# Transformer block: gated linear attention, cross-attention and a feed-forward layer

A Trainium2 kernel in raw Bass, and a series of changes to it. Each change is traced through the code, then its result is given.

The kernel runs a set-up block and then three phases, `gla_phase`, `attention_phase` and `ffn_phase`, each a block in which several engines run their own instruction streams. In `gla_phase` a software pipeline walks `GROUPS` = 16 groups of two batches: `steps` unrolls the first and last steps, runs the middle ones in a dynamic loop, and `there` guards each stage by its group index. A stage for group n = g + 1 projects gates and queries into PSUM, clamps them into `pre`, and turns them into decays, while stages for g, g - 1 and g - 2 finish earlier groups. Inside a phase the engines are ordered by counting semaphores: in most cases a producer adds one per group and a consumer waits for the group index plus one. `after` waits only when the required count is above zero or is a loop value, and `apart` adds one to the semaphore `passed`.

## The inputs

The reference program's inputs, by name, type and shape:

~~~text
x: float32 [32, 112, 256]
ctx_512: float32 [32, 375, 128]
L0_attn_W_in: float32 [768, 256]
L0_attn_W_out: float32 [256, 256]
L0_attn_W_g1: float32 [128, 256]
L0_attn_W_g2: float32 [256, 128]
L0_attn_ln_w: float32 [256]
L0_xattn_Wq: float32 [256, 256]
L0_xattn_bq: float32 [256]
L0_xattn_Wk: float32 [128, 256]
L0_xattn_bk: float32 [256]
L0_xattn_Wv: float32 [128, 256]
L0_xattn_bv: float32 [256]
L0_xattn_Wo: float32 [256, 256]
L0_xattn_bo: float32 [256]
L0_ffn_W1: float32 [1024, 256]
L0_ffn_b1: float32 [1024]
L0_ffn_W2: float32 [256, 1024]
L0_ffn_b2: float32 [256]
L0_ffn_scale: float32 []
~~~

## The kernel

This version passes the check below. Parts that the changes do not touch are left out, as marked.

~~~python
import numpy as np
import concourse.bass as bass
from concourse import mybir
from contextlib import ExitStack
F32 = mybir.dt.float32
BF16 = mybir.dt.bfloat16
I32 = mybir.dt.int32
ALU = mybir.AluOpType
ACT = mybir.ActivationFunctionType
AX = mybir.AxisListType
B, S, E = 32, 112, 256
D = 128
H = E // D
KE = E // 128
SC, C = 375, 128
NH, DK = 16, 16
HID = 1024
EPS = 1e-5
LEFT = [[(0, 1, 112, 64, 63)], [(0, 2, 64, 32, 31)], [(0, 3, 32, 16, 15)], [(0, 7, 16, 8, 7)]]
RIGHT = [[(64, 1, 112, 48, 63)], [(32, 2, 64, 16, 31), (48, 1, 112, 16, 31)], [(16, 3, 32, 16, 15)], [(8, 7, 16, 8, 7)]]
BASE = 8
BASE_CUT = 3
LEVELS = len(LEFT) + 1
LOG_MAX = 20.0
GATE_MAX = 40.0
SEG = 4
GT = 2 * S
GROUPS = B // 2
# ... lines 29 to 31 left out
def constants():
# ... lines 33 to 52 left out
    vmask = np.ones((128, CHUNKS), f)
    vmask[0:CHUNK[1] + 128 - CHUNK[2], 2] = 0
    row = np.arange(128)
    batch_of = np.where(row % 32 < FB * LR, row % 32 // LR, -1)
    own_batch = (batch_of[:, None] == np.arange(FT)[None, :] // S).astype(f)
    own_rows = np.repeat((row[:, None] % LR == np.arange(LR)[None, :]).astype(f)[:, :, None], E // LR, axis=2)
    import ml_dtypes
    return {"c_own_batch": own_batch, "c_own_rows": own_rows, "c_sel": sel, "c_vmask": vmask, "c_identb": ident.astype(ml_dtypes.bfloat16), "c_ident": ident, "c_masks": np.ascontiguousarray(masks), "c_keep": keep.reshape(128, SEG * S)}
def after(eng, sem, value):
    if not isinstance(value, int) or value > 0:
        eng.wait_ge(sem, value)
def apart(eng, m):
    eng.sem_inc(m.passed, 1)
def there(g, n):
    return not isinstance(g, int) or 0 <= g < n
def steps(eng, first, lo, hi, last, step):
    for g in range(first, lo):
        step(g, g // 2, g % 2)
    with eng.Fori(0, (hi - lo) // 2) as i:
        for k in range(2):
            step(i * 2 + (lo + k), i + lo // 2, k)
    for g in range(hi, last):
        step(g, g // 2, g % 2)
# ... lines 76 to 85 left out
def gla_phase(nc, m, ctx, io):
    def sb(name, shape, dt=F32):
        return ctx.enter_context(nc.sbuf_tensor(name, shape, dt))
    def sem(name):
        return ctx.enter_context(nc.semaphore(name))
    W = SEG * S
# ... lines 92 to 135 left out
    N = GROUPS
    def seg(ap):
        return ap.rearrange("p (g s) -> p g s", g=SEG)
    with nc.Block() as block:
        @block.sync
        def _(sp):
            sp.dma_start(w_in[:, :, :], io["W_inT"].rearrange("(k p) n -> p k n", p=128)).then_inc(s["w_here"], 16)
            sp.dma_start(w_g1[:, :, :], io["W_g1T"].rearrange("(k p) n -> p k n", p=128)).then_inc(s["w_here"], 16)
            sp.dma_start(w_g2[:, :], io["W_g2T"]).then_inc(s["w_here"], 16)
            sp.dma_start(w_out[:, :, :], io["W_outT"].rearrange("(k p) n -> p k n", p=128)).then_inc(s["w_here"], 16)
            sp.dma_start(ln_w[:, :], io["ln_w"]).then_inc(s["w_here"], 16)
            sp.dma_start(masks[:, :, :], io["c_masks"].rearrange("p (l n) -> p l n", l=LEVELS)).then_inc(s["w_here"], 16)
            sp.dma_start(keep[:, :], io["c_keep"]).then_inc(s["w_here"], 16)
            def step(g, half, k):
                if there(g, N):
                    after(sp, s["v_ps"], g - 1)
                    apart(sp, m)
                    sp.dma_start(xT[k][:, :, :], io["xT"][:, :, bass.ds(g * GT, GT)].rearrange("k p n -> p k n")).then_inc(xT_in[k], 16)
                    after(sp, s["r1_done"], g - 1)
                    apart(sp, m)
                    sp.dma_start(xr[k][:, :, :], io["x"][bass.ds(g * 2, 2), :, :].rearrange("b s e -> s b e")).then_inc(xr_in[k], 16)
            steps(sp, 0, 2, N, N, step)
        WTS = 7 * 16
        @block.tensor
        def _(pe):
            pe.wait_ge(s["w_here"], WTS)
            def step(g, half, k):
                n, nk, nhalf = g + 1, 1 - k, (half + k) if not isinstance(g, int) else (g + 1) // 2
                if there(n, N):
                    pe.wait_ge(xT_in[nk], nhalf * 16 + 16)
                    after(pe, s["pre_lg"], n)
                    for h in range(H):
                        for e in range(KE):
                            mm = pe.matmul(lg_bank[:, h * GT:(h + 1) * GT], w_in[:, e, 2 * E + h * D:2 * E + (h + 1) * D],
                                           xT[nk][:, e, :], start=(e == 0), stop=(e == KE - 1))
                    mm.then_inc(s["lg_ps"], 1)
                    after(pe, s["q_done"], n)
                    for h in range(H):
                        for e in range(KE):
                            mm = pe.matmul(q_bank[:, h * GT:(h + 1) * GT], w_in[:, e, E + h * D:E + (h + 1) * D],
                                           xT[nk][:, e, :], start=(e == 0), stop=(e == KE - 1))
                    mm.then_inc(s["q_ps"], 1)
                if there(g - 2, N):
                    pe.wait_ge(s["x1_done"], g - 1)
# ... lines 180 to 185 left out
                if there(g, N):
                    pe.wait_ge(s["hats_done"], g + 1)
                    for l in range(LEVELS):
                        turn = g * LEVELS + l
# ... lines 190 to 217 left out
                if there(g, N):
                    pe.wait_ge(s["a_masked"], g * LEVELS + LEVELS)
                    pe.wait_ge(s["v_sb"], g + 1)
                    after(pe, s["og_done"], g)
# ... lines 222 to 227 left out
                if there(g - 1, N):
                    pe.wait_ge(s["onT_sb"], g)
                    pe.wait_ge(s["gpre_done"], g + 2 if there(g + 1, N) else N)
                    for b in range(2):
                        for e in range(KE):
                            mm = pe.matmul(gate_bank[0:S, b * E:(b + 1) * E], onT[:, e, b * S:(b + 1) * S], w_out[:, e, :],
                                           start=(e == 0), stop=(e == KE - 1))
                    mm.then_inc(s["att_ps"], 1)
            pe.wait_ge(s["lnw_folded"], 1)
            steps(pe, -1, 2, N - 2, N + 2, step)
        @block.vector
        def _(dve):
            for k in range(2):
                dve.memset(kh[k][:, :, :, :], 0.0)
                dve.memset(qh[k][:, :, :, :], 0.0)
                dve.memset(aT[k][:, :], 0.0)
            dve.memset(dist[:, :, :, :], 0.0).then_inc(s["zeroed"], 1)
            dve.wait_ge(s["w_here"], WTS)
            for e in range(KE):
                mul = dve.tensor_scalar(w_out[:, e, :], w_out[:, e, :], ln_w[:, e:e + 1], None, ALU.mult)
            mul.then_inc(s["lnw_folded"], 1)
            dve.wait_ge(s["zeroed"], 1)
            def step(g, half, k):
                n, nk = g + 1, 1 - k
                if there(n, N):
                    dve.wait_ge(s["lg_ps"], n + 1)
                    after(dve, s["e_done"], n)
                    dve.tensor_scalar(pre[:, 0, :], lg_bank[:, 0:W], -LOG_MAX, None, ALU.max).then_inc(s["pre_lg"], 1)
                    dve.wait_ge(s["q_ps"], n + 1)
                    dve.tensor_scalar(pre[:, 1, :], q_bank[:, 0:W], -GATE_MAX, None, ALU.max).then_inc(s["pre_q"], 1)
                if there(g - 1, N):
                    dve.wait_ge(s["o_ps"], g)
                    dve.wait_ge(s["gate_done"], g)
                    dve.tensor_tensor(og[:, :, :].rearrange("p b e -> p (b e)"), o_bank[0:S, :], gate[nk][:, :], ALU.mult).then_inc(s["og_done"], 1)
                    dve.wait_ge(s["og_done"], g)
                    for b in range(2):
                        bn = dve.bn_stats(st[:, 0, b, :], og[:, b, :])
                    bn.then_inc(s["st_done"], 1)
                    dve.wait_ge(s["st_done"], g)
                    apart(dve, m)
                    for b in range(2):
                        bn = dve.bn_aggr(mv[:, 0, b, :], st[:, 0, b, :])
                    bn.then_inc(s["mv_done"], 1)
                if there(g, N):
                    for l in range(LEVELS):
                        if l == 2 and there(g - 1, N):
                            dve.wait_ge(s["rstd_done"], g)
                            after(dve, s["onT_ps"], g - 1)
                            for b in range(2):
                                ts = dve.tensor_scalar(on[:, b, :], og[:, b, :], mv[:, 0, b, 0:1], rstd[:, 0, b:b + 1], ALU.subtract, ALU.mult)
                            ts.then_inc(s["on_done"], 1)
                        dve.wait_ge(s["a_ps"], g * LEVELS + l + 1)
                        after(dve, s["a_masked"], g * LEVELS + l)
                        if l == 0:
                            after(dve, s["o_ps"], g - 1)
                        apart(dve, m)
                        dve.copy_predicated(aT[k][:, :], masks[:, l, :], a_bank[(k * LEVELS + l) % 2][0:S, 0:W]).then_inc(s["a_masked"], 1)
                elif there(g - 1, N):
                    dve.wait_ge(s["rstd_done"], g)
# ... lines 287 to 290 left out
                if there(n, N):
                    dve.wait_ge(s["l_done"], n + 1)
                    after(dve, s["dist_done"], n)
                    dve.tensor_tensor_scan(cum[:, :, :].rearrange("p g s -> p (g s)"), keep[:, :], lp[:, 0, :], 0.0, ALU.mult, ALU.add).then_inc(s["cum_done"], 1)
                    dve.wait_ge(s["f_done"], n + 1)
                    after(dve, s["hats_done"], n)
                    dve.tensor_scalar(kk[:, :, :].rearrange("p g s -> p (g s)"), sg[:, 0, :], -1.0, 1.0, ALU.mult, ALU.add).then_inc(s["k_done"], 1)
                    dve.tensor_tensor(qq[:, :, :].rearrange("p g s -> p (g s)"), q_bank[:, 0:W], sg[:, 1, :], ALU.mult).then_inc(s["q_done"], 1)
                    dve.wait_ge(s["cum_done"], n + 1)
                    after(dve, s["dec_done"], n)
                    for l in range(LEVELS - 1):
# ... lines 302 to 305 left out
                    run = (0, S // BASE, BASE, BASE, BASE_CUT)
                    dve.tensor_tensor(blocks(dist[:, LEVELS - 1], run), blocks(cum, run), cuts(cum, run), ALU.subtract).then_inc(s["dist_done"], 1)
                    dve.wait_ge(s["gate_ps"], n + 1)
                    after(dve, s["gex_done"], n)
                    dve.tensor_scalar(gpre[:, :], gate_bank[0:S, :], -GATE_MAX, None, ALU.max).then_inc(s["gpre_done"], 1)
                if there(g - 1, N):
                    dve.wait_ge(s["att_ps"], g)
                    dve.wait_ge(xr_in[nk], nhalf_prev(g, half, k) * 16 + 16)
                    dve.tensor_tensor(r1[:, :, :].rearrange("p b e -> p (b e)"), gate_bank[0:S, :], xr[nk][:, :, :].rearrange("p b e -> p (b e)"), ALU.add).then_inc(s["r1_done"], 1)
                    dve.wait_ge(s["r1_done"], g)
                    for b in range(2):
                        bn = dve.bn_stats(st[:, 1, b, :], r1[:, b, :])
                    bn.then_inc(s["st2_done"], 1)
                    dve.wait_ge(s["st2_done"], g)
                    apart(dve, m)
                    for b in range(2):
                        bn = dve.bn_aggr(mv[:, 1, b, :], st[:, 1, b, :])
                    bn.then_inc(s["mv2_done"], 1)
                    dve.wait_ge(s["rstd2_done"], g)
                    after(dve, s["x1T_ps"], g - 2)
                    after(dve, s["x1_kept"], g - 2)
                    for b in range(2):
                        ts = dve.tensor_scalar(x1[nk][:, b, :], r1[:, b, :], mv[:, 1, b, 0:1], rstd[:, 1, b:b + 1], ALU.subtract, ALU.mult)
                    ts.then_inc(s["x1_done"], 1)
            def nhalf_prev(g, half, k):
                return (g - 1) // 2 if isinstance(g, int) else half + (k - 1)
            steps(dve, -1, 2, N - 2, N + 2, step)
        @block.scalar
        def _(act):
            act.wait_ge(s["zeroed"], 1)
            def step(g, half, k):
                n, nk = g + 1, 1 - k
                if there(g - 1, N):
                    act.wait_ge(s["mv_done"], g)
                    act.activation(lnv[:, 0, :], mv[:, 0, :, 1], ACT.Ln, bias=m.eps[0:S, :]).then_inc(s["lnv_done"], 1)
                    act.wait_ge(s["lnv_done"], g)
                    after(act, s["on_done"], g - 1)
                    act.activation(rstd[:, 0, :], lnv[:, 0, :], ACT.Exp, scale=-0.5).then_inc(s["rstd_done"], 1)
                if there(n, N):
                    act.wait_ge(s["pre_lg"], n + 1)
                    act.wait_ge(s["pre_q"], n + 1)
                    act.activation(ex[:, :, :], pre[:, :, :], ACT.Exp, scale=-1.0).then_inc(s["e_done"], 1)
                    act.wait_ge(s["e_done"], n + 1)
                    after(act, s["cum_done"], n)
                    act.activation(lp[:, :, :], ex[:, :, :], ACT.Ln, bias=m.one[:, :]).then_inc(s["l_done"], 1)
                    act.wait_ge(s["l_done"], n + 1)
                    after(act, s["k_done"], n)
                    after(act, s["q_done"], n)
                    act.activation(sg[:, :, :], lp[:, :, :], ACT.Exp, scale=-1.0).then_inc(s["f_done"], 1)
                if there(g - 2, N):
                    act.wait_ge(s["x1T_ps"], g - 1)
                    act.activation(m.x1T[:, :, bass.ds((g - 2) * GT, GT)], v_bank[:, 0:W].rearrange("p (k n) -> p k n", k=KE), ACT.Copy).then_inc(s["x1T_sb"], 1)
                if there(n, N):
                    act.wait_ge(s["g1_ps"], n + 1)
                    after(act, s["gate_ps"], n)
                    act.activation(g1[:, :], g1_bank[:, 0:GT], ACT.Copy).then_inc(s["g1_sb"], 1)
                    act.wait_ge(s["v_ps"], n + 1)
                    after(act, s["o_ps"], n - 1)
                    act.activation(vv[nk][:, :], v_bank[0:S, :], ACT.Copy).then_inc(s["v_sb"], 1)
                    act.wait_ge(s["dist_done"], n + 1)
                    after(act, s["hats_done"], n)
                    act.activation(dec[:, 0:LEVELS, :, :], dist[:, :, :, :], ACT.Exp, scale=-1.0)
                    act.activation(dec[:, LEVELS, :, :], dist[:, LEVELS - 1, :, :], ACT.Exp).then_inc(s["dec_done"], 1)
                if there(g - 1, N):
                    act.wait_ge(s["onT_ps"], g)
                    after(act, s["att_ps"], g - 1)
                    act.activation(onT[:, :, :], g1_bank[:, 0:W].rearrange("p (k n) -> p k n", k=KE), ACT.Copy).then_inc(s["onT_sb"], 1)
                if there(n, N):
                    act.wait_ge(s["gpre_done"], n + 1)
                    act.activation(gex[:, :], gpre[:, :], ACT.Exp, scale=-1.0).then_inc(s["gex_done"], 1)
                    act.wait_ge(s["gex_done"], n + 1)
                    act.activation(gex[:, :], gex[:, :], ACT.Ln, bias=m.one[0:S, :]).then_inc(s["glog_done"], 1)
                    act.wait_ge(s["glog_done"], n + 1)
                    after(act, s["og_done"], n - 1)
                    act.activation(gate[nk][:, :], gex[:, :], ACT.Exp, scale=-1.0).then_inc(s["gate_done"], 1)
                if there(g - 1, N):
                    act.wait_ge(s["mv2_done"], g)
                    act.activation(lnv[:, 1, :], mv[:, 1, :, 1], ACT.Ln, bias=m.eps[0:S, :]).then_inc(s["lnv2_done"], 1)
                    act.wait_ge(s["lnv2_done"], g)
                    after(act, s["x1_done"], g - 1)
                    act.activation(rstd[:, 1, :], lnv[:, 1, :], ACT.Exp, scale=-0.5).then_inc(s["rstd2_done"], 1)
            steps(act, -1, 2, N - 2, N + 2, step)
        @block.gpsimd
        def _(pool):
            pool.wait_ge(s["zeroed"], 1)
            def step(g, half, k):
                n, nk = g + 1, 1 - k
                if there(g - 2, N):
                    pool.wait_ge(s["x1_done"], g - 1)
                    pool.tensor_tensor(m.xres[:, bass.ds((g - 2) * 2, 2), :], x1[k][:, :, :], m.bo_rows[:, :, :], ALU.add).then_inc(s["x1_kept"], 1)
                if there(n, N):
                    pool.wait_ge(s["dec_done"], n + 1)
                    pool.wait_ge(s["k_done"], n + 1)
                    pool.wait_ge(s["q_done"], n + 1)
                    after(pool, s["a_ps"], (n - 1) * LEVELS)
                    for l in range(LEVELS - 1):
                        for run in LEFT[l]:
                            pool.tensor_tensor(blocks(kh[nk][:, l], run), blocks(kk, run), blocks(dec[:, l], run), ALU.mult)
                        for run in RIGHT[l]:
                            pool.tensor_tensor(blocks(qh[nk][:, l], run), blocks(qq, run), blocks(dec[:, l], run), ALU.mult)
                    pool.tensor_tensor(qh[nk][:, LEVELS - 1], qq[:, :, :], dec[:, LEVELS - 1], ALU.mult)
                    pool.tensor_tensor(kh[nk][:, LEVELS - 1], kk[:, :, :], dec[:, LEVELS], ALU.mult).then_inc(s["hats_done"], 1)
            steps(pool, -1, 2, N - 2, N + 2, step)
K_PART = [0, 0, 1, 1, 0, 2]
Q_PART = [0, 1, 0, 1, 2, 0]
TERMS = len(K_PART)
SHIFT_ROW = TERMS * DK
CHUNK = [0, 128, SC - 128]
CHUNKS = len(CHUNK)
UNITS = NH // 4
SLOTS = UNITS * CHUNKS
VW = DK + 1
PIECES = 6
PAIRS = B // 2
def attention_phase(nc, m, ctx, io):
    def sb(name, shape, dt=F32):
        return ctx.enter_context(nc.sbuf_tensor(name, shape, dt))
    def sem(name):
        return ctx.enter_context(nc.semaphore("a_" + name))
    W = 4 * S
# ... lines 426 to 443 left out
    KS = [sb(f"KS{k}", [SHIFT_ROW + 1, NH, 2 * SC], BF16) for k in range(2)]
    QS = [sb(f"QS{k}", [SHIFT_ROW + 1, NH, GT], BF16) for k in range(2)]
    V = [sb(f"V{k}", [128, 2, CHUNKS, NH, VW]) for k in range(2)]
    RING = 3
    PT = [sb(f"PT{k}", [128, W]) for k in range(RING)]
# ... lines 449 to 460 left out
    kscr = nc.dram_tensor("k_parts", (PAIRS, 3, KE, 128, 2 * SC), BF16, kind="Internal").ap()
    qscr = nc.dram_tensor("q_parts", (PAIRS, 3, KE, 128, GT), BF16, kind="Internal").ap()
    names = ("w_here ready bq_scaled ctxK_in ctxV_in k_ps q_ps v_ps k_sb q_sb v_sb k1 k2r k2 k3 q1 q2r q2 q3 "
             "kscr_in qscr_in stack_in max_ps max_done mT_ps mT_sb st_ps pt_done pv_ps aT_done zb_ps lz_done rz_done "
             "aN_done wo_ps r2_done st_done mv_done lnv_done rstd_done x2_done x2T_ps x2T_sb x2_kept").split()
    s = {n: sem(n) for n in names}
    mrow_in = [sem(f"mrow_in{j}") for j in range(2)]
    lt_out = [sem(f"lt_out{j}") for j in range(2)]
    st_bank, mx_bank, pv_bank, pj_bank, misc = m.bank[0:2], m.bank[2:4], m.bank[4], m.bank[5:7], m.bank[7]
    N = PAIRS
    NW = 9 * 16
    def pieces(p, j):
        if j == 0:
            todo = [("k", p + 2, (t, b), t * 2 + b) for t in range(KE) for b in range(2)] + [("q", p + 2, t, t) for t in range(KE)]
        else:
            todo = [("v", p + 1, (b, c), b * CHUNKS + c) for b in range(2) for c in range(CHUNKS)]
        return {2 * i: x + ((i % 2),) for i, x in enumerate(todo)}
    COUNT = {"k": 4, "q": 2, "v": 6}
    with nc.Block() as block:
        @block.sync
        def _(sp):
            for dst, src in ((wk[:, :], io["Wk"]), (wv[:, :], io["Wv"]), (wq[:, :, :], io["Wq"].rearrange("(k p) n -> p k n", p=128)),
                             (wo[:, :, :], io["Wo_units"]), (sel[:, :], io["c_sel"]), (vmask[:, :], io["c_vmask"]),
                             (bk[:, :], io["bk"]), (bq[:, :], io["bq"]), (idb[:, :], io["c_identb"])):
                sp.dma_start(dst, src).then_inc(s["w_here"], 16)
            def step(p, half, k):
                nk = 1 - k
                if there(p + 2, N):
                    after(sp, s["k_ps"], (p + 2) * 4)
                    apart(sp, m)
                    sp.dma_start(ctxK[:, :], io["ctxT"][:, bass.ds((p + 2) * 2 * SC, 2 * SC)]).then_inc(s["ctxK_in"], 16)
                if there(p + 1, N):
                    after(sp, s["st_ps"], p * 2 * SLOTS)
                    apart(sp, m)
                    sp.wait_ge(s["kscr_in"], (p + 2) * 32)
                    apart(sp, m)
                    sp.wait_ge(s["qscr_in"], (p + 2) * 16)
                    for t in range(TERMS):
                        rows = slice(t * DK, (t + 1) * DK)
                        apart(sp, m)
                        sp.dma_start(KS[nk][rows, :, :], kscr[bass.ds(p + 1, 1), K_PART[t]].rearrange("a t (h d) n -> d (a t h) n", d=DK)).then_inc(s["stack_in"], 16)
                        apart(sp, m)
                        sp.dma_start(QS[nk][rows, :, :], qscr[bass.ds(p + 1, 1), Q_PART[t]].rearrange("a t (h d) n -> d (a t h) n", d=DK)).then_inc(s["stack_in"], 16)
                    after(sp, s["v_ps"], (p + 1) * 6)
                    apart(sp, m)
                    sp.dma_start(ctxV[:, :], io["ctxT"][:, bass.ds((p + 1) * 2 * SC, 2 * SC)]).then_inc(s["ctxV_in"], 16)
                for j in range(2):
                    b = p * 2 + j - 1
                    if there(b, B):
                        sp.wait_ge(s["x2_done"], b + 1)
                        for part in range(2):
                            first = 1 + 2 * LR * part
                            apart(sp, m)
                            sp.dma_start(m.lt[part, bass.ds(b, 1)].rearrange("a t e -> t (a e)"), x2[1 - j][first:first + 2 * LR:2, :]).then_inc(lt_out[1 - j], 16)
                if there(p + 2, N):
                    for t in range(KE):
# ... lines 517 to 526 left out
        def _(pe):
# ... lines 528 to 555 left out
            def step(p, half, k):
                nk = 1 - k
                for j in range(2):
                    b = p * 2 + j
                    work = pieces(p, j)
                    for slot in range(SLOTS):
# ... lines 562 to 606 left out
                        if there(b + 1, B) and slot == 8:
                            pe.wait_ge(s["max_done"], (b + 1) * NH + NH)
                            after(pe, s["r2_done"], b if there(b, B) else 0)
                            pe.transpose(misc[0:NH, 0:S // 2].bitcast(BF16), nm[:, :], idb[0:S, 0:S]).then_inc(s["mT_ps"], 1)
            def last_piece(p, j, slot):
                i = slot // 2
# ... lines 613 to 620 left out
                return s["v_sb"], (p + 1) * 6 + i - 1
            steps(pe, -2, 2, N - 2, N + 1, step)
        @block.vector
        def _(dve):
            dve.wait_ge(s["w_here"], NW)
            dve.memset(pv_bank[:, :], 0.0)
            for k in range(2):
                dve.memset(KS[k][SHIFT_ROW:SHIFT_ROW + 1, :, :], 1.0)
                for j in range(2):
                    for c in range(CHUNKS):
                        dve.tensor_scalar(V[k][:, j, c, :, DK], V[k][:, j, c, :, DK], 0.0, vmask[:, c:c + 1], ALU.mult, ALU.add) if False else \
                            dve.tensor_copy(V[k][:, j, c, :, DK:DK + 1], vmask[:, c:c + 1].to_broadcast([128, NH, 1]))
            dve.tensor_scalar(bqs[:, :], bq[:, :], DK ** -0.5, None, ALU.mult).then_inc(s["ready"], 1)
            def step(p, half, k):
                for j in range(2):
                    b = p * 2 + j
                    for slot in range(SLOTS):
                        if there(b + 1, B) and slot < NH // 2:
                            for h in (2 * slot, 2 * slot + 1):
                                dve.wait_ge(s["max_ps"], (b + 1) * NH + h + 1)
                                if h == 0:
                                    after(dve, s["mT_ps"], b + 1)
                                dve.tensor_reduce(nm[:, h:h + 1], mx_bank[h % 2][0:S, 0:SC], AX.X, ALU.max, negate=True).then_inc(s["max_done"], 1)
                        if there(b - 1, B):
                            if slot == 4:
                                dve.wait_ge(s["rz_done"], b)
                                after(dve, s["wo_ps"], b - 1)
                                dve.tensor_tensor(aN[:, :], aT[:, :], rz[:, :], ALU.mult).then_inc(s["aN_done"], 1)
                            if slot == 6:
                                dve.wait_ge(s["wo_ps"], b)
                                dve.tensor_tensor(r2[:, :], misc[0:S, 0:E], m.xres[:, bass.ds(b - 1, 1), :].rearrange("p a e -> p (a e)"), ALU.add).then_inc(s["r2_done"], 1)
                                dve.wait_ge(s["r2_done"], b)
                                dve.bn_stats(st[:, :], r2[:, :]).then_inc(s["st_done"], 1)
                                dve.wait_ge(s["st_done"], b)
                                apart(dve, m)
                                dve.bn_aggr(mv[:, :], st[:, :]).then_inc(s["mv_done"], 1)
                            if slot == 8:
                                dve.wait_ge(s["rstd_done"], b)
                                after(dve, s["x2T_ps"], b - 2)
                                after(dve, s["x2_kept"], b - 2)
                                if there(b - 3, B):
                                    dve.wait_ge(lt_out[1 - j], ((b - 1) // 2 if isinstance(b, int) else p + j - 1) * 32)
                                dve.tensor_scalar(x2[1 - j][:, :], r2[:, :], mv[:, 0:1], rstd[:, 0:1], ALU.subtract, ALU.mult).then_inc(s["x2_done"], 1)
            steps(dve, -2, 2, N - 2, N + 1, step)
        @block.scalar
        def _(act):
            act.wait_ge(s["w_here"], NW)
            act.wait_ge(s["ready"], 1)
            def step(p, half, k):
                nk = 1 - k
                for j in range(2):
                    b = p * 2 + j
                    work = pieces(p, j)
                    for slot in range(SLOTS):
                        if there(b, B):
                            n = b * SLOTS + slot
                            act.wait_ge(s["st_ps"], n + 1)
                            after(act, s["pv_ps"], n + 1 - RING)
                            act.activation(PT[(j * SLOTS + slot) % RING][:, :], st_bank[slot % 2][:, 0:W], ACT.Exp).then_inc(s["pt_done"], 1)
                        if there(b - 1, B):
                            if slot == 0:
# ... lines 682 to 684 left out
                            if slot == 2:
# ... lines 686 to 688 left out
                                after(act, s["aN_done"], b - 1)
                                act.activation(rz[:, :], lz[:, :], ACT.Exp, scale=-1.0).then_inc(s["rz_done"], 1)
                            if slot == 7:
                                act.wait_ge(s["mv_done"], b)
# ... lines 693 to 726 left out
        def _(pool):
            def split(whole, rest, parts, first, second_rest, second, third, n):
                apart(pool, m)
                pool.tensor_scalar(parts[0], whole, 1.0, None, ALU.mult).then_inc(first, 1)
                pool.wait_ge(first, n)
                pool.tensor_tensor(rest, whole, parts[0], ALU.subtract).then_inc(second_rest, 1)
                pool.wait_ge(second_rest, n)
                apart(pool, m)
                pool.tensor_scalar(parts[1], rest, 1.0, None, ALU.mult).then_inc(second, 1)
                pool.wait_ge(second, n)
                pool.tensor_tensor(parts[2], rest, parts[1], ALU.subtract).then_inc(third, 1)
            def step(p, half, k):
                if there(p + 2, N):
                    q = p + 2
                    for t in range(KE):
                        pool.wait_ge(s["k_sb"], q * 4 + 2 * t + 2)
                        after(pool, s["kscr_in"], q * 32)
                        split(kf[:, t, :], kr[:, t, :], [kp[:, c, t, :] for c in range(3)], s["k1"], s["k2r"], s["k2"], s["k3"], q * 2 + t + 1)
                    pool.wait_ge(s["q_sb"], q * 2 + 2)
                    after(pool, s["qscr_in"], q * 16)
                    split(qf[:, :, :], qr[:, :, :], [qp[:, c] for c in range(3)], s["q1"], s["q2r"], s["q2"], s["q3"], q + 1)
                for j in range(2):
                    b = p * 2 + j - 1
                    if there(b, B):
                        pool.wait_ge(s["x2_done"], b + 1)
                        pool.tensor_tensor(m.xres[:, bass.ds(b, 1), :].rearrange("p a e -> p (a e)"), x2[1 - j][:, :], m.b2_rows[:, :], ALU.add).then_inc(s["x2_kept"], 1)
            steps(pool, -2, 2, N - 2, N + 1, step)
FB = 4
FT = FB * S
FGROUPS = B // FB
LR = 4
TILES = HID // 128
def ffn_phase(nc, m, ctx, io):
    def sb(name, shape, dt=F32):
        return ctx.enter_context(nc.sbuf_tensor(name, shape, dt))
    def sem(name):
        return ctx.enter_context(nc.semaphore("f_" + name))
    R = FB * LR
# ... lines 765 to 789 left out
    N = FGROUPS
    NW = 6 * 16
# ... lines 792 to 798 left out
    with nc.Block() as block:
        @block.sync
        def _(sp):
            for dst, src in ((w1[:, :, :], io["W1T"].rearrange("(k p) n -> p k n", p=128)), (w2[:, :, :], io["W2T"].rearrange("(k p) n -> p k n", p=128)),
                             (b1[:, :], io["b1"]), (scale[:, :], io["scale"]), (own_batch[:, :], io["c_own_batch"]),
                             (own_rows[:, :, :], io["c_own_rows"])):
                sp.dma_start(dst, src).then_inc(s["w_here"], 16)
            sp.wait_ge(s["zeroed"], 1)
            def step(g):
                if there(g + 1, N):
                    n = g + 1
                    after(sp, s["h_ps"], n * TILES)
                    for i in range(LR):
                        apart(sp, m)
                        sp.dma_start(even1[i:R:LR, i, :], m.lt[0, bass.ds(n * FB, FB), i, :]).then_inc(s["even1_in"], 16)
                    after(sp, s["spread_done"], n)
                    for r in range(LR):
                        apart(sp, m)
                        sp.dma_start(even2[32 * r:32 * r + R, :], m.lt[1, bass.ds(n * FB, FB), :, :].rearrange("b i e -> (b i) e")).then_inc(s["even2_in"], 16)
                if there(g - 1, N):
                    sp.wait_ge(s["x3_done"], g)
                    apart(sp, m)
                    sp.dma_start(io["out"][bass.ds((g - 1) * FB, FB), :, :].rearrange("b s e -> s b e"), x3[:, :, :]).then_inc(s["out_done"], 16)
            steps1(sp, step)
            sp.wait_ge(s["out_done"], N * 16)
# ... lines 824 to 866 left out
        def _(dve):
            dve.memset(even1[:, :, :], 0.0)
            dve.memset(even2[:, :], 0.0)
            dve.memset(spread2[:, :, :], 0.0)
            dve.memset(t_bank[:, :], 0.0)
            dve.memset(cm[:, :], 0.0).then_inc(s["zeroed"], 1)
            dve.wait_ge(s["zeroed"], 1)
            dve.wait_ge(s["w_here"], NW)
            def step(g):
                if there(g - 1, N):
                    after(dve, s["x3_done"], g - 1)
                    for y in range(2):
                        dve.wait_ge(s["y_ps"], (g - 1) * 2 + y + 1)
                        dve.tensor_tensor(r3[:, 2 * y:2 * y + 2, :], y_bank[y][0:S, :].rearrange("p (b e) -> p b e", b=2),
                                          m.xres[:, bass.ds((g - 1) * FB + 2 * y, 2), :], ALU.add).then_inc(s["r3_done"], 1)
                    for b in range(FB):
                        dve.wait_ge(s["r3_done"], (g - 1) * 2 + b // 2 + 1)
                        bn = dve.bn_stats(st[:, b, :], r3[:, b, :])
                    bn.then_inc(s["st_done"], 1)
                    dve.wait_ge(s["st_done"], g)
                    apart(dve, m)
                    for b in range(FB):
                        bn = dve.bn_aggr(mv[:, b, :], st[:, b, :])
                    bn.then_inc(s["mv_done"], 1)
                if there(g, N):
                    dve.wait_ge(s["even2_in"], (g + 1) * LR * 16)
                    for r in range(LR):
                        rows = slice(32 * r, 32 * r + R)
                        a = even2[rows, r:E:LR]
                        src = bass.AP(tensor=a.tensor, offset=a.offset, ap=[list(a.ap[0]), [0, LR], list(a.ap[1])])
                        tt = dve.tensor_tensor(spread2[rows, :, :], src, own_rows[rows, :, :], ALU.mult)
                    tt.then_inc(s["spread_done"], 1)
                if there(g + 1, N):
                    dve.wait_ge(s["c_ps"], g + 2)
                    dve.scalar_tensor_tensor(cm[0:R, :], c_bank[0:R, 0:FT], scale[0:R, 0:1], own_batch[0:R, :], ALU.mult, ALU.mult).then_inc(s["cm_done"], 1)
                if there(g, N):
                    dve.wait_ge(s["t_ps"], g + 1)
                    dve.scalar_tensor_tensor(tm[:, :], t_bank[:, 0:FT], scale[:, 0:1], own_batch[:, :], ALU.mult, ALU.mult).then_inc(s["tm_done"], 1)
                if there(g - 1, N):
                    dve.wait_ge(s["rstd_done"], g)
                    after(dve, s["out_done"], (g - 1) * 16)
                    for b in range(FB):
                        ts = dve.tensor_scalar(x3[:, b, :], r3[:, b, :], mv[:, b, 0:1], rstd[:, b:b + 1], ALU.subtract, ALU.mult)
                    ts.then_inc(s["x3_done"], 1)
            steps1(dve, step)
        @block.scalar
        def _(act):
            act.wait_ge(s["w_here"], NW)
            def odd(n, first):
                a = m.x1T[:, :, bass.ds(n * FT, FT)].rearrange("p k (b s) -> p k b s", b=FB)
                return a[:, :, :, first:first + 2 * LR:2]
            def step(g):
                if there(g, N):
                    for t in range(TILES):
                        act.wait_ge(s["h_ps"], g * TILES + t + 1)
                        act.activation(hT[:, t, :], h_bank[t % len(h_bank)][:, 0:FT], ACT.Gelu, bias=b1[:, t:t + 1]).then_inc(s["gelu_done"], 1)
                        if t == 0:
                            after(act, s["t_ps"], g)
                            for e in range(KE):
                                cp = act.activation(odd2[:, e], odd(g, 10)[:, e], ACT.Copy)
                            cp.then_inc(s["odd2_done"], 1)
                            if there(g + 1, N):
                                after(act, s["c_ps"], g + 1)
                                for e in range(KE):
                                    cp = act.activation(odd1[:, e], odd(g + 1, 2)[:, e], ACT.Copy)
                                cp.then_inc(s["odd1_done"], 1)
                elif there(g + 1, N):
                    for e in range(KE):
                        cp = act.activation(odd1[:, e], odd(g + 1, 2)[:, e], ACT.Copy)
                    cp.then_inc(s["odd1_done"], 1)
                if there(g - 1, N):
                    act.wait_ge(s["mv_done"], g)
                    act.activation(lnv[:, :], mv[:, :, 1], ACT.Ln, bias=m.eps[0:S, :]).then_inc(s["lnv_done"], 1)
                    act.wait_ge(s["lnv_done"], g)
                    after(act, s["x3_done"], g - 1)
                    act.activation(rstd[:, :], lnv[:, :], ACT.Exp, scale=-0.5).then_inc(s["rstd_done"], 1)
            steps1(act, step)
def setup_phase(nc, m, ctx, io):
    def sb(name, shape, dt=F32):
        return ctx.enter_context(nc.sbuf_tensor(name, shape, dt))
    with ExitStack() as own:
        here = own.enter_context(nc.semaphore("s_here"))
        filled = own.enter_context(nc.semaphore("s_filled"))
        spread = own.enter_context(nc.semaphore("s_spread"))
        rows_ps = own.enter_context(nc.semaphore("s_rows_ps"))
        kept = own.enter_context(nc.semaphore("s_kept"))
        m.passed = ctx.enter_context(nc.semaphore("passed"))
        wo = own.enter_context(nc.sbuf_tensor("s_wo", [128, KE, E], F32))
        bv = own.enter_context(nc.sbuf_tensor("s_bv", [128, KE], F32))
        bvs = own.enter_context(nc.sbuf_tensor("s_bvs", [128, KE, S], F32))
        row = own.enter_context(nc.sbuf_tensor("s_row", [1, 2 * E], F32))
        ones = own.enter_context(nc.sbuf_tensor("s_ones", [128, S], F32))
        with nc.Block() as block:
            @block.sync
            def _(sp):
                sp.dma_start(m.ident[:, :], io["c_ident"]).then_inc(here, 16)
                sp.dma_start(wo[:, :, :], io["Wo"].rearrange("(k p) n -> p k n", p=128)).then_inc(here, 16)
                sp.dma_start(bv[:, :], io["bv"]).then_inc(here, 16)
                sp.dma_start(row[0:1, 0:E], io["bo"].rearrange("(a n) -> a n", a=1)).then_inc(here, 16)
                sp.dma_start(row[0:1, E:2 * E], io["b2"].rearrange("(a n) -> a n", a=1)).then_inc(here, 16)
            @block.vector
            def _(dve):
                dve.memset(m.eps[:, :], EPS)
                dve.memset(m.one[:, :], 1.0)
                dve.memset(ones[:, :], 1.0).then_inc(filled, 1)
                dve.wait_ge(filled, 1)
                dve.wait_ge(here, 5 * 16)
                for e in range(KE):
                    ts = dve.tensor_scalar(bvs[:, e, :], ones[:, :], bv[:, e:e + 1], None, ALU.mult)
                ts.then_inc(spread, 1)
                dve.wait_ge(rows_ps, 1)
                for b in range(2):
                    cp = dve.tensor_copy(m.bo_rows[:, b, :], m.bank[0][0:S, 0:E])
                cp.then_inc(kept, 1)
                dve.tensor_copy(m.b2_rows[:, :], m.bank[1][0:S, 0:E]).then_inc(kept, 1)
                dve.wait_ge(kept, 2)
            @block.tensor
            def _(pe):
                pe.wait_ge(spread, 1)
                for e in range(KE):
                    pe.matmul(m.bank[0][0:S, 0:E], bvs[:, e, :], wo[:, e, :], start=(e == 0), stop=False)
                pe.matmul(m.bank[0][0:S, 0:E], ones[0:1, :], row[0:1, 0:E], start=False, stop=True)
                pe.matmul(m.bank[1][0:S, 0:E], ones[0:1, :], row[0:1, E:2 * E], start=True, stop=True).then_inc(rows_ps, 1)
def program(nc, io):
    with ExitStack() as ctx:
        m = Memory()
        m.bank = [ctx.enter_context(nc.psum_tensor(f"bank{i}", [128, 512], F32)) for i in range(8)]
        m.ident = ctx.enter_context(nc.sbuf_tensor("ident", [128, 128], F32))
        m.eps = ctx.enter_context(nc.sbuf_tensor("eps", [128, 1], F32))
        m.one = ctx.enter_context(nc.sbuf_tensor("one", [128, 1], F32))
        m.bo_rows = ctx.enter_context(nc.sbuf_tensor("bo_rows", [S, 2, E], F32))
        m.b2_rows = ctx.enter_context(nc.sbuf_tensor("b2_rows", [S, E], F32))
        m.xres = ctx.enter_context(nc.sbuf_tensor("xres", [S, B, E], F32))
        m.lt = nc.dram_tensor("lora_tokens", (2, B, LR, E), F32, kind="Internal").ap()
        m.x1T = ctx.enter_context(nc.sbuf_tensor("x1T", [128, KE, B * S], F32))
# ... lines 1002 to 1027 left out
def kernel(**inputs):
# ... lines 1029 to 1032 left out
    io = {k: nc.dram_tensor("in_" + k, v.shape, mybir.dt.from_np(v.dtype), kind="ExternalInput").ap() for k, v in arrays.items()}
    io["out"] = nc.dram_tensor("out", (B, S, E), F32, kind="ExternalOutput").ap()
# ... lines 1035 to 1038 left out
~~~

## The check

Each version is built for the chip and then run in the instruction-level simulator with its race detector on. The run must end, and the outputs must be finite and agree with the reference within bounds. A version can fail by a data race (a PSUM bank conflict among them), a semaphore race, a deadlock, NaN or inf, wrong values, a read of memory that it has not written, or a refusal by the build. The simulator fills memory that was never written with NaN and refuses most reads of bytes that still belong to an earlier tile.

## Change 1, to the kernel above

This one passes the check and is taken as given; a later change starts from it.

~~~diff
--- before.py
+++ after.py
@@ -16,6 +16,8 @@
 NH, DK = 16, 16
 HID = 1024
 EPS = 1e-5
+GELU = "gelu_and_others"
+LOG_EXP = "natural_log_exp_and_others"
 LEFT = [[(0, 1, 112, 64, 63)], [(0, 2, 64, 32, 31)], [(0, 3, 32, 16, 15)], [(0, 7, 16, 8, 7)]]
 RIGHT = [[(64, 1, 112, 48, 63)], [(32, 2, 64, 16, 31), (48, 1, 112, 16, 31)], [(16, 3, 32, 16, 15)], [(8, 7, 16, 8, 7)]]
 BASE = 8
~~~

## Change 2, on top of change 1

~~~diff
--- before.py
+++ after.py
@@ -58,8 +58,7 @@
     batch_of = np.where(row % 32 < FB * LR, row % 32 // LR, -1)
     own_batch = (batch_of[:, None] == np.arange(FT)[None, :] // S).astype(f)
     own_rows = np.repeat((row[:, None] % LR == np.arange(LR)[None, :]).astype(f)[:, :, None], E // LR, axis=2)
-    import ml_dtypes
-    return {"c_own_batch": own_batch, "c_own_rows": own_rows, "c_sel": sel, "c_vmask": vmask, "c_identb": ident.astype(ml_dtypes.bfloat16), "c_ident": ident, "c_masks": np.ascontiguousarray(masks), "c_keep": keep.reshape(128, SEG * S)}
+    return {"c_own_batch": own_batch, "c_own_rows": own_rows, "c_sel": sel, "c_vmask": vmask, "c_ident": ident, "c_masks": np.ascontiguousarray(masks), "c_keep": keep.reshape(128, SEG * S)}
 def after(eng, sem, value):
     if not isinstance(value, int) or value > 0:
         eng.wait_ge(sem, value)
@@ -334,6 +333,7 @@
             steps(dve, -1, 2, N - 2, N + 2, step)
         @block.scalar
         def _(act):
+            act.preload_act_table_set(LOG_EXP)
             act.wait_ge(s["zeroed"], 1)
             def step(g, half, k):
                 n, nk = g + 1, 1 - k
@@ -470,7 +470,7 @@
     lt_out = [sem(f"lt_out{j}") for j in range(2)]
     st_bank, mx_bank, pv_bank, pj_bank, misc = m.bank[0:2], m.bank[2:4], m.bank[4], m.bank[5:7], m.bank[7]
     N = PAIRS
-    NW = 9 * 16
+    NW = 8 * 16
     def pieces(p, j):
         if j == 0:
             todo = [("k", p + 2, (t, b), t * 2 + b) for t in range(KE) for b in range(2)] + [("q", p + 2, t, t) for t in range(KE)]
@@ -483,7 +483,7 @@
         def _(sp):
             for dst, src in ((wk[:, :], io["Wk"]), (wv[:, :], io["Wv"]), (wq[:, :, :], io["Wq"].rearrange("(k p) n -> p k n", p=128)),
                              (wo[:, :, :], io["Wo_units"]), (sel[:, :], io["c_sel"]), (vmask[:, :], io["c_vmask"]),
-                             (bk[:, :], io["bk"]), (bq[:, :], io["bq"]), (idb[:, :], io["c_identb"])):
+                             (bk[:, :], io["bk"]), (bq[:, :], io["bq"])):
                 sp.dma_start(dst, src).then_inc(s["w_here"], 16)
             def step(p, half, k):
                 nk = 1 - k
@@ -626,6 +626,7 @@
         def _(dve):
             dve.wait_ge(s["w_here"], NW)
             dve.memset(pv_bank[:, :], 0.0)
+            dve.tensor_copy(idb[:, :], m.ident[:, :])
             for k in range(2):
                 dve.memset(KS[k][SHIFT_ROW:SHIFT_ROW + 1, :, :], 1.0)
                 for j in range(2):
@@ -666,6 +667,7 @@
             steps(dve, -2, 2, N - 2, N + 1, step)
         @block.scalar
         def _(act):
+            act.preload_act_table_set(LOG_EXP)
             act.wait_ge(s["w_here"], NW)
             act.wait_ge(s["ready"], 1)
             def step(p, half, k):
@@ -919,6 +921,7 @@
                 return a[:, :, :, first:first + 2 * LR:2]
             def step(g):
                 if there(g, N):
+                    act.preload_act_table_set(GELU)
                     for t in range(TILES):
                         act.wait_ge(s["h_ps"], g * TILES + t + 1)
                         act.activation(hT[:, t, :], h_bank[t % len(h_bank)][:, 0:FT], ACT.Gelu, bias=b1[:, t:t + 1]).then_inc(s["gelu_done"], 1)
@@ -937,6 +940,7 @@
                         cp = act.activation(odd1[:, e], odd(g + 1, 2)[:, e], ACT.Copy)
                     cp.then_inc(s["odd1_done"], 1)
                 if there(g - 1, N):
+                    act.preload_act_table_set(LOG_EXP)
                     act.wait_ge(s["mv_done"], g)
                     act.activation(lnv[:, :], mv[:, :, 1], ACT.Ln, bias=m.eps[0:S, :]).then_inc(s["lnv_done"], 1)
                     act.wait_ge(s["lnv_done"], g)
~~~

The change adds `preload_act_table_set` calls on the scalar engine and fills `idb` by a vector copy of `m.ident` instead of a transfer of `c_identb`, with `NW` lowered to match. Two things are to be checked: whether every tensor-engine read of `idb` is ordered after the copy that writes it, and whether each activation finds its function in the table set loaded before it.

`dve.tensor_copy(idb[:, :], m.ident[:, :])` reads `m.ident`, whose arrival the vector engine awaited in set-up with `dve.wait_ge(here, 5 * 16)`. Its source is the same `ident` that `ident.astype(ml_dtypes.bfloat16)` supplied. The printed reader, `pe.transpose(misc[0:NH, 0:S // 2].bitcast(BF16), nm[:, :], idb[0:S, 0:S])`, waits for `max_done` at (b + 1) * NH + NH, which is 16 for b = -1. Those increments come from `dve.tensor_reduce` instructions behind the copy on the vector queue, which the Trainium skill's page "PSUM — Partial Sum Buffer" calls strict FIFO. Eight transfers remain, and 8 * 16 equals `NW`.

On the scalar engine, the printed lines of `gla_phase` use `Ln`, `Exp` and `Copy`, and those of `attention_phase` use `Exp`. The Trainium skill's page "ScalarE: Activation LUTs" puts exp and ln in `natural_log_exp_and_others`, copy in every set, and says that the back end loads a set wherever an activation needs one. In `ffn_phase` the `GELU` call precedes `ACT.Gelu`, and the `LOG_EXP` call precedes `ACT.Ln` and `ACT.Exp`. Both stand inside `step`, under `there(g, N)` and `there(g - 1, N)`, so every step that runs one of these stages repeats its call; the `elif` branch runs only `Copy`.

Verdict: it passes the check.

Result: the version passed the check.

## Change 3, to the kernel above

~~~diff
--- before.py
+++ after.py
@@ -341,16 +341,17 @@
                     act.wait_ge(s["lnv_done"], g)
                     after(act, s["on_done"], g - 1)
                     act.activation(rstd[:, 0, :], lnv[:, 0, :], ACT.Exp, scale=-0.5).then_inc(s["rstd_done"], 1)
-                if there(n, N):
-                    act.wait_ge(s["pre_lg"], n + 1)
-                    act.wait_ge(s["pre_q"], n + 1)
+                f = g + 2
+                if there(f, N):
+                    act.wait_ge(s["pre_lg"], f + 1)
+                    act.wait_ge(s["pre_q"], f + 1)
                     act.activation(ex[:, :, :], pre[:, :, :], ACT.Exp, scale=-1.0).then_inc(s["e_done"], 1)
-                    act.wait_ge(s["e_done"], n + 1)
-                    after(act, s["cum_done"], n)
+                    act.wait_ge(s["e_done"], f + 1)
+                    after(act, s["cum_done"], f)
                     act.activation(lp[:, :, :], ex[:, :, :], ACT.Ln, bias=m.one[:, :]).then_inc(s["l_done"], 1)
-                    act.wait_ge(s["l_done"], n + 1)
-                    after(act, s["k_done"], n)
-                    after(act, s["q_done"], n)
+                    act.wait_ge(s["l_done"], f + 1)
+                    after(act, s["k_done"], f)
+                    after(act, s["q_done"], f)
                     act.activation(sg[:, :, :], lp[:, :, :], ACT.Exp, scale=-1.0).then_inc(s["f_done"], 1)
                 if there(g - 2, N):
                     act.wait_ge(s["x1T_ps"], g - 1)
@@ -362,10 +363,6 @@
                     act.wait_ge(s["v_ps"], n + 1)
                     after(act, s["o_ps"], n - 1)
                     act.activation(vv[nk][:, :], v_bank[0:S, :], ACT.Copy).then_inc(s["v_sb"], 1)
-                    act.wait_ge(s["dist_done"], n + 1)
-                    after(act, s["hats_done"], n)
-                    act.activation(dec[:, 0:LEVELS, :, :], dist[:, :, :, :], ACT.Exp, scale=-1.0)
-                    act.activation(dec[:, LEVELS, :, :], dist[:, LEVELS - 1, :, :], ACT.Exp).then_inc(s["dec_done"], 1)
                 if there(g - 1, N):
                     act.wait_ge(s["onT_ps"], g)
                     after(act, s["att_ps"], g - 1)
@@ -378,6 +375,11 @@
                     act.wait_ge(s["glog_done"], n + 1)
                     after(act, s["og_done"], n - 1)
                     act.activation(gate[nk][:, :], gex[:, :], ACT.Exp, scale=-1.0).then_inc(s["gate_done"], 1)
+                if there(f, N):
+                    act.wait_ge(s["dist_done"], f + 1)
+                    after(act, s["hats_done"], f)
+                    act.activation(dec[:, 0:LEVELS, :, :], dist[:, :, :, :], ACT.Exp, scale=-1.0)
+                    act.activation(dec[:, LEVELS, :, :], dist[:, LEVELS - 1, :, :], ACT.Exp).then_inc(s["dec_done"], 1)
                 if there(g - 1, N):
                     act.wait_ge(s["mv2_done"], g)
                     act.activation(lnv[:, 1, :], mv[:, 1, :, 1], ACT.Ln, bias=m.eps[0:S, :]).then_inc(s["lnv2_done"], 1)
~~~

The change makes the scalar engine's `gla_phase` step compute `ex`, `lp`, `sg` and `dec` for group `f = g + 2` instead of `n`, with `dec` moved after `gate`. Two things are to be checked: whether `steps(act, -1, ...)` gives every group a step in which it is `f`, and whether the vector engine can signal `pre_lg`, `pre_q` and `dist_done` for `f` when the scalar engine waits.

`steps(act, -1, 2, N - 2, N + 2, step)` begins at g = -1, where f = g + 2 is 1. With N = 16, the guard `there(f, N)` admits f from 1 to 15, so no step serves group 0. The first wait in the first step is `act.wait_ge(s["pre_lg"], f + 1)`, which asks for 2.

The vector engine still works on n = g + 1. Its step g = -1 writes `pre` for group 0, which brings `pre_lg` to 1. The same step then reaches `dve.wait_ge(s["l_done"], n + 1)`, which asks for 1. The second `pre_lg` increment belongs to its step g = 0, behind that wait.

`l_done` is added to only by the scalar engine's `lp` activation, which stands after its `pre_lg` wait. So the scalar engine waits at `pre_lg` 1 of 2 for the vector engine, and the vector engine waits at `l_done` 0 of 1 for the scalar engine. The missing group 0 would also leave `dec_done` one short of 16, but the `pre_lg` wait comes first in program order. Neither engine moves again.

Verdict: it deadlocks.

Result: the version deadlocked.

~~~text
DeadlockException: Deadlock detected!
simulate(): machine quiescent with 25 timeline(s) still parked — deadlock:
  core 0 I-1161: parked on SemWait { wait: SyncWait { sync_type: semaphore, id: 119, ant_name: Some("g_pre_lg"), wait_mode: sem_ge_imm, wait_value: Some(2), wait_reg: None }, receive_overhead_ns: 4 }
  core 0 I-129: parked on SemWait { wait: SyncWait { sync_type: semaphore, id: 144, ant_name: Some("g_r1_done"), wait_mode: sem_ge_reg, wait_value: None, wait_reg: Some("SP_tmp_117") }, receive_overhead_ns: 0 }
  core 0 I-1428: parked on SemWait { wait: SyncWait { sync_type: semaphore, id: 128, ant_name: Some("g_dec_done"), wait_mode: sem_ge_imm, wait_value: Some(1), wait_reg: None }, receive_overhead_ns: 8 }
[cut]
~~~

## Change 4, to the kernel above

~~~diff
--- before.py
+++ after.py
@@ -147,23 +147,24 @@
             sp.dma_start(masks[:, :, :], io["c_masks"].rearrange("p (l n) -> p l n", l=LEVELS)).then_inc(s["w_here"], 16)
             sp.dma_start(keep[:, :], io["c_keep"]).then_inc(s["w_here"], 16)
             def step(g, half, k):
+                if there(g + 2, N):
+                    after(sp, s["v_ps"], g + 1)
+                    apart(sp, m)
+                    sp.dma_start(xT[k][:, :, :], io["xT"][:, :, bass.ds((g + 2) * GT, GT)].rearrange("k p n -> p k n")).then_inc(xT_in[k], 16)
                 if there(g, N):
-                    after(sp, s["v_ps"], g - 1)
-                    apart(sp, m)
-                    sp.dma_start(xT[k][:, :, :], io["xT"][:, :, bass.ds(g * GT, GT)].rearrange("k p n -> p k n")).then_inc(xT_in[k], 16)
                     after(sp, s["r1_done"], g - 1)
                     apart(sp, m)
                     sp.dma_start(xr[k][:, :, :], io["x"][bass.ds(g * 2, 2), :, :].rearrange("b s e -> s b e")).then_inc(xr_in[k], 16)
-            steps(sp, 0, 2, N, N, step)
+            steps(sp, -2, 2, N - 2, N, step)
         WTS = 7 * 16
         @block.tensor
         def _(pe):
             pe.wait_ge(s["w_here"], WTS)
             def step(g, half, k):
-                n, nk, nhalf = g + 1, 1 - k, (half + k) if not isinstance(g, int) else (g + 1) // 2
-                if there(n, N):
-                    pe.wait_ge(xT_in[nk], nhalf * 16 + 16)
-                    after(pe, s["pre_lg"], n)
+                n, nk = g + 1, 1 - k
+                if there(g + 2, N):
+                    pe.wait_ge(xT_in[k], half * 16 + 32)
+                    after(pe, s["pre_lg"], g + 2)
                     for h in range(H):
                         for e in range(KE):
                             mm = pe.matmul(lg_bank[:, h * GT:(h + 1) * GT], w_in[:, e, 2 * E + h * D:2 * E + (h + 1) * D],
~~~

The change moves the `xT` loads and the tensor engine's guard and first waits for the `lg_bank` and `q_bank` matmuls to group `g + 2`, starting the sync engine's steps at -2. Two things are to be checked: whether those matmuls read the `xT` buffer whose arrival `xT_in[k]` signals, and whether `steps(pe, -1, ...)` reaches every group under the guard `there(g + 2, N)`.

In the tensor engine's step, `pe.wait_ge(xT_in[k], half * 16 + 32)` awaits buffer k, while the matmul operand is still `xT[nk][:, e, :]` with nk = 1 - k. At g = -1, k is 1 and half is -1: the wait asks for 16 on `xT_in[1]`, where the sync engine loads group 1, but the operand is `xT[0]`, whose arrival is not awaited. This is a fault, yet the engine must first pass the next wait.

`steps(pe, -1, 2, N - 2, N + 2, step)` begins at g = -1, where g + 2 is 1, so group 0 gets no `lg_bank` matmul and 15 of 16 groups are served. The line `after(pe, s["pre_lg"], g + 2)` then asks for `pre_lg` at 1.

`pre_lg` is added to only by the vector engine. Its step g = -1 has n = 0 and starts with `dve.wait_ge(s["lg_ps"], n + 1)`, asking for 1. `lg_ps` is added to only by the matmuls behind the tensor engine's `pre_lg` wait. Both counts are 0 and both engines wait for 1, so the circle closes before any matmul reads `xT`.

Verdict: it deadlocks.

Result: the version deadlocked.

~~~text
DeadlockException: Deadlock detected!
simulate(): machine quiescent with 52 timeline(s) still parked — deadlock:
  core 0 I-107: parked on SemWait { wait: SyncWait { sync_type: semaphore, id: 111, ant_name: Some("g_v_ps"), wait_mode: sem_ge_imm, wait_value: Some(1), wait_reg: None }, receive_overhead_ns: 0 }
  core 0 I-1161: parked on SemWait { wait: SyncWait { sync_type: semaphore, id: 119, ant_name: Some("g_pre_lg"), wait_mode: sem_ge_imm, wait_value: Some(1), wait_reg: None }, receive_overhead_ns: 4 }
  core 0 I-1436: parked on SemWait { wait: SyncWait { sync_type: semaphore, id: 128, ant_name: Some("g_dec_done"), wait_mode: sem_ge_imm, wait_value: Some(1), wait_reg: None }, receive_overhead_ns: 8 }
[cut]
~~~
